# Two cross-attention and feed-forward layers with ternary and FP4-quantised weights

A Trainium2 kernel in raw Bass, and a series of changes to it. Each change is traced through the code, then its result is given.

The kernel takes eight groups of 512 rows, each as four tiles of 128, through a cross-attention and a ternary feed-forward layer and then a second cross-attention and a gated FP4 feed-forward layer. SP, Pool, ACT, DVE and PE each run their own program; `phase_a` walks through attention steps, and `phase_b` walks through slots in which the first feed-forward layer of one group is interleaved with the gated layer ("stage 4") of the group in front of it. PE works in eight PSUM banks: in stage 4 `gate_up` fills banks 4 and 5, the transposes of `hq` in `post` go through bank 6, and the down product goes to bank 7. ACT and DVE evacuate the banks, and SP stores `x3`. All order between engines comes from semaphores that are never reset: `want` waits for `g * per[name]` plus a count within the group.

## The inputs

The reference program's inputs, by name, type and shape:

~~~text
x: float32 [2, 2048, 512]
ctx_1024: float32 [2, 77, 512]
mask_BxS2_bf0: bool [2, 77]
g_xattn: float32 [2]
g_ffn: float32 [2]
L0_xattn_W: float32 [512, 512]
L0_xattn_b: float32 [512]
L0_ffn_w_up: float32 [2048, 512]
L0_ffn_w_down: float32 [512, 2048]
L1_xattn_Wq: float32 [512, 512]
L1_xattn_bq: float32 [512]
L1_xattn_Wkv: float32 [512, 1024]
L1_xattn_bkv: float32 [1024]
L1_xattn_Wout: float32 [512, 512]
L1_xattn_bout: float32 [512]
L1_ffn_gate_w: float32 [2048, 512]
L1_ffn_up_w: float32 [2048, 512]
L1_ffn_down_w: float32 [512, 2048]
L1_ffn_s_in: float32 [1]
L1_ffn_s_in_down: float32 [1]
~~~

## The kernel

This version passes the check below. Parts that the changes do not touch are left out, as marked.

~~~python
import numpy as np
import concourse.bass as bass
from concourse import mybir
from contextlib import ExitStack
F32, F16, BF16, F8 = mybir.dt.float32, mybir.dt.float16, mybir.dt.bfloat16, mybir.dt.float8e4
U8, U16, U32 = mybir.dt.uint8, mybir.dt.uint16, mybir.dt.uint32
ALU = mybir.AluOpType
ACT = mybir.ActivationFunctionType
AX = mybir.AxisListType
P = 128
B, S, D = 2, 2048, 512
M = 77
F = 2048
KD = D // P
KF = F // P
TILES = 4
T = TILES * P
GROUPS = B * S // T
HEADS, HD = 16, 32
HC = P // HD
NC = HEADS // HC
BLOCK = 16
PIECES = F * D // (P * F)
LN_EPS, RMS_EPS = 1e-5, 1e-8
FP4_MAX, FP8_MAX = 6.0, 448.0
SHRINK = 2.0 ** -14
ROUND8 = 1.5 * 2.0 ** 20
SLOT_UP, SLOT_DOWN = 0, KF
SLOT_SQ, SLOT_MS = KF + 2, KF + 3
SLOT_DOWN2 = [KF + 4 * (t + 1) for t in range(TILES)]
SLOT_NORM3 = SLOT_DOWN2[-1] + 1
SLOT_T3, SLOT_Q = SLOT_NORM3 + 1, SLOT_NORM3 + 2
SLOTS = SLOT_Q + NC + 1
SLOT_X4 = 8
TILE_AT = [9 + 6 * t for t in range(TILES)]
GU_AT = {TILE_AT[t] + n: 4 * t + n for t in range(TILES) for n in range(4)}
QUANT_PARTS = 5
QUANT_AT = {TILE_AT[t] + 4 + i: (t, q) for t in range(TILES) for i, q in enumerate(((0, 1, 2), (3, 4)))}
POST_AT = {TILE_AT[t] + (10 if t < TILES - 1 else 8): t for t in range(TILES)}
PREP_SLOTS = SLOT_NORM3
FP4_PIECES = [(n, i) for n in range(3) for i in range(PIECES)]
N_PARTS = QUANT_PARTS * len(FP4_PIECES)
PREP_AT = {s: [divmod(j, QUANT_PARTS) for j in range(N_PARTS * s // PREP_SLOTS, N_PARTS * (s + 1) // PREP_SLOTS)]
           for s in range(PREP_SLOTS)}
TURN_AT = {s: [m for m in range(2 * PIECES) if (m, QUANT_PARTS - 1) in PREP_AT[s]] for s in range(PREP_SLOTS)}
NORM1_AT = 2
START1 = (3, 4, 9, 10)
VAR2_AT = START1[-1] + 7
NORM2_AT = VAR2_AT + 2
T2_AT = [NORM2_AT + 1 + t for t in range(TILES)]
STEPS = max(TILES * NC + 10, T2_AT[-1] + 2)
DVE_STEPS = 128
RADD = bass.bass_isa.ReduceOp.add
RMAX = bass.bass_isa.ReduceOp.max
def build(nc, x, ctx_t, ctx_n, mask, gates, s_in_r, w0, w0_t, b0_c, w_up_t, w_dn_t, wq, bq_c, wkv, bk_c,
          bv_r, wout, bout_r, gate_w, up_w, down_w, out):
    with ExitStack() as ctx:
        def sb(name, shape, dt):
            return ctx.enter_context(nc.sbuf_tensor(name, shape, dt))
        w_up = sb("w_up", [P, KD, F], F8)
        w_dn = sb("w_dn", [P, KF, D], F8)
        w_gate = sb("w_gate", [P, KD, F], BF16)
        w_gup = sb("w_gup", [P, KD, F], BF16)
        w_down = sb("w_down", [P, KF, D], BF16)
        w_q = [sb(f"w_q{i}", [P, KD, D], F16) for i in range(2)]
        w_o = [sb(f"w_o{i}", [P, KD, D], F16) for i in range(2)]
        keys0 = [sb(f"keys0{i}", [P, KD, B, M], F16) for i in range(2)]
        vals0 = [sb(f"vals0{i}", [M, B, D], F16) for i in range(2)]
        keys1 = [sb(f"keys1{i}", [P, B, NC, HC, M], F16) for i in range(2)]
        vals1 = [sb(f"vals1{i}", [M, B, D], F16) for i in range(2)]
        row_one = sb("row_one", [P, P], F16)
# ... lines 72 to 75 left out
        ident = sb("ident", [P, P], F32)
        ident_b = sb("ident_b", [P, P], BF16)
        ones = sb("ones", [P, 1], F32)
        powers = sb("powers", [P, 2, TILES], F32)
        def cols(name, n):
            return sb(name, [P, n], F32)
# ... lines 82 to 100 left out
        def f32_at(at, n):
            return region[:, at:at + 2 * n].bitcast(F32)
# ... lines 103 to 126 left out
        rs3, rr3 = sb("rs3", [P, 2, HEADS], F32), cols("rr3", HEADS)
        hid = sb("hid", [P, F], F32)
        pair = sb("pair", [P, 2, F], F16)
        code, hq = pair[:, 0, :], pair[:, 1, :].bitcast(BF16)
        spare = pair[:, :, :].rearrange("p r f -> p (r f)").bitcast(F32)
        xqt = sb("xqt", [P, KD, T], BF16)
        hqt = sb("hqt", [P, KF, P], BF16)
        th = sb("th", [P, 2, D], F32)
        NB = F // BLOCK
        amax, sc, ex, sr = (cols(n, NB) for n in ("amax", "sc", "ex", "sr"))
        sc_b = sb("sc_b", [P, NB], BF16)
        kept = [w_down[:, 0:2, :].rearrange("p a d -> p (a d)")[:, 2 * NB * (m % 4):2 * NB * (m % 4 + 1)].bitcast(F32)
                if m < 4 else
                w_down[:, 2:4, :].rearrange("p a d -> p (a d)")[:, 2 * NB * (m % 4):2 * NB * (m % 4 + 1)].bitcast(F32)
                if m < 8 else
                hqt[:, :, :].rearrange("p a d -> p (a d)")[:, 2 * NB * (m % 4):2 * NB * (m % 4 + 1)].bitcast(F32)
                for m in range(len(FP4_PIECES))]
        piece_in = (hid[:, :], x3[:, :, :].rearrange("p t d -> p (t d)"))
        ct = xb[:, 0:2, :].rearrange("p a d -> p (a d)")[:, 0:KD * B * M].rearrange("p (k n) -> p k n", k=KD)
        et = g32[:, :, :].rearrange("p a d -> p (a d)")[:, 0:KD * B * M].rearrange("p (k n) -> p k n", k=KD)
        mask_b = xqt[0:1, 2, :].bitcast(U8)[:, 0:B * M].rearrange("p (b m) -> p b m", b=B)
        w0_s = stage_w[:, 0:2048].rearrange("p (k d) -> p k d", k=KD)
        w0t_s = stage_w[:, 2048:4096].rearrange("p (k d) -> p k d", k=KD)
        wkv_s = stage_w[:, 4096:8192].rearrange("p (k d) -> p k d", k=KD)
        hid_w = hid[:, :].rearrange("p (k d) -> p k d", k=KD)
        bank = [ctx.enter_context(nc.psum_tensor(f"bank{i}", [P, D], F32)) for i in range(8)]
        bank_b = [b[:, :].bitcast(BF16) for b in bank]
        names = ("pool_step pool_const dve_step dve_const loaded_small loaded_w0 loaded_kv loaded_q loaded_x "
                 "loaded_o loaded_up loaded_dn loaded_piece0 loaded_piece1 split ctx_psum ctx_done tern_part tern_done wsum_all "
                 "wmax_part wmax_all pe_passed dve_passed piece_read piece_codes wt_psum wt_done tanh_done").split()
        per = dict(xin=32, sdev=1, var1=1, var2=1, var3=1, var4=1, rstd1=1, rstd2=1, rstd3=1, rstd4=1,
                   xn1=4, xn2=4, xn3=4, tr1=4, tr2=4, tr3=4, xh1=4, xh2=4, xh3=4, xl1=4, xl2=4, xl3=4,
                   sc1=4, nm1=4, ex1=4, p1t=4, p1h=4, p1l=4, o1=4, x1=4,
                   up=16, g32=16, hh=16, hl=16, sq=15, acc=16, ssq=1, ms=1, rms=1, dn=4, x2=4,
                   qp=4, q32=4, qh=4, ql=4, sc3=16, nm3=16, p3=16, p3t=16, p3h=16,
                   p3l=16, o3=16, on3=4, ott=4, oth=4, otl=4, out3=4, x3=4,
                   xq=1, xqp=2, xqt=2, gu=16, th=16, hg=16, hid=16, hq=4, hqp=8, hqt=8, dn4=4,
                   out4=4, stored=32)
        sm = {n: ctx.enter_context(nc.semaphore("p_" + n)) for n in names}
        sg = {n: ctx.enter_context(nc.semaphore("g_" + n)) for n in per}
        def tile_at(n, lag):
            t, c = divmod(n - lag, NC)
            return t if c == NC - 1 and 0 <= t < TILES else None
        def tile1_at(n, lag):
            return START1.index(n - lag) if n - lag in START1 else None
        def want(eng, name, g, k=None):
            eng.wait_ge(sg[name], g * per[name] + (per[name] if k is None else k))
        x_g_ap = x.rearrange("b (g t p) d -> g b p t d", t=TILES // B, p=P)
        out_g_ap = out.rearrange("b (g t p) d -> g b p t d", t=TILES // B, p=P)
        block = ctx.enter_context(nc.Block())
        @block.sync
        def _(sp):
            def load(dst, src, name):
                sp.dma_start(dst, src).then_inc(sm[name], 16)
            def load_x(g):
                for b in range(B):
                    sp.dma_start(xin[:, 2 * b:2 * b + 2, :], x_g_ap[g, b]).then_inc(sg["xin"], 16)
            def chunks(w, k):
                return w.rearrange("(k p) d -> p k d", k=k)
            def load_piece(dst, n, i, m):
                name = f"loaded_piece{m % 2}"
                w = (gate_w, up_w, down_w)[n].rearrange("(p i) d -> p i d", i=BLOCK)
                if n < 2:
                    load(dst.rearrange("p (i d) -> p i d", i=4), w[:, 4 * i:4 * i + 4, :], name)
                else:
                    load(dst.rearrange("p (i d) -> p i d", i=BLOCK), w[:, :, i * P:(i + 1) * P], name)
# ... lines 193 to 209 left out
            sp.wait_ge(sm["split"], 2)
            for m, (n, i) in enumerate(FP4_PIECES):
                if m < 2:
                    sp.wait_ge(sm["ctx_done"], 3)
# ... lines 214 to 224 left out
            def store(g):
                for b in range(B):
                    want(sp, "out4", g, 2 * b + 2)
                    sp.dma_start(out_g_ap[g, b], x3[:, 2 * b:2 * b + 2, :]).then_inc(sg["stored"], 16)
# ... lines 229 to 236 left out
        def _(pool):
# ... lines 238 to 247 left out
            def root(stage, g):
                want(pool, f"var{stage}", g)
                s = 1 if stage == 4 else 0
                eng.tensor_tensor(rstd[:, s, :], ve[:, s, :], powers[:, 0, :], ALU.pow).then_inc(sg[f"rstd{stage}"], 1)
            def norms12(g):
                root(1, g)
                want(pool, "var2", g)
                eng.tensor_tensor(sdev[:, :], mv[:, 0, :, 1], powers[:, 1, :], ALU.pow).then_inc(sg["sdev"], 1)
                root(2, g)
            def phase_b(g, s4):
                for f in range(KF):
                    want(pool, "hh", g, f + 1)
                    eng.tensor_tensor(ht[1][:, f, :], g32[:, f % 2, :], ht[0][:, f, :], ALU.subtract).then_inc(sg["hl"], 1)
                    if f:
                        want(pool, "sq", g, f)
                        want(pool, "acc", g, f)
                        eng.tensor_tensor(acc[:, :], acc[:, :], sq[:, :], ALU.add).then_inc(sg["acc"], 1)
                    if f == 0 and s4 is not None:
                        root(4, s4)
                want(pool, "ms", g)
                eng.tensor_tensor(rms[:, :], ms[:, :], powers[:, 1, :], ALU.pow).then_inc(sg["rms"], 1)
                root(3, g)
# ... lines 270 to 278 left out
        def _(act):
            eng = nc.scalar
            act.wait_ge(sm["loaded_small"], 5 * 16)
            eng.activation(tg[:, :], gate_in[:, :], ACT.Tanh).then_inc(sm["tanh_done"], 1)
            for i, name in enumerate(("loaded_up", "loaded_dn")):
                act.wait_ge(sm[name], 16)
                eng.activation(w_gate[:, :, :].rearrange("p k f -> p (k f)"), stage_w, ACT.Abs,
                               accum_out=wsum[:, i:i + 1]).then_inc(sm["tern_part"], 1)
            def x_hi(stage, g, t):
                want(act, f"tr{stage}", g, t + 1)
                eng.activation(xt[0][:, :, t * P:(t + 1) * P],
                               bank[t % 2][:, :].rearrange("p (k t) -> p k t", k=KD),
                               ACT.Copy).then_inc(sg[f"xh{stage}"], 1)
            def stage1(g, n):
                if (u := tile1_at(n, 1)) is not None:
                    x_hi(1, g, u)
                if (u := tile1_at(n, 3)) is not None:
                    want(act, "nm1", g, u + 1)
                    eng.activation(p1[:, u % 2, :], bank[u % 2][:, 0:M], ACT.Exp, bias=nm1[:, u:u + 1],
                                   accum_out=rs1[:, u:u + 1]).then_inc(sg["ex1"], 1)
                if (u := tile1_at(n, 4)) is not None:
                    want(act, "p1t", g, u + 1)
                    eng.activation(pt1[0][:, u % 2, :], bank[u % 2][0:M, P:2 * P], ACT.Copy).then_inc(sg["p1h"], 1)
                if n - 1 in T2_AT:
                    x_hi(2, g, T2_AT.index(n - 1))
            def up(g, f, first):
                want(act, "up", g, f + 1)
                if f >= 2:
                    want(act, "hl", g, f - 1)
                eng.activation(g32[:, f % 2, :], bank[f % 2][:, :], ACT.Gelu).then_inc(sg["g32"], 1)
                eng.activation(ht[0][:, f, :], bank[f % 2][:, :], ACT.Gelu).then_inc(sg["hh"], 1)
                want(act, "g32", g, f + 1)
                if f == 0:
                    if not first:
                        want(act, "ssq", g - 1)
                    eng.activation(acc[:, :], g32[:, 0, :], ACT.Square).then_inc(sg["acc"], 1)
                else:
                    if f >= 2:
                        want(act, "acc", g, f)
                    eng.activation(sq[:, :], g32[:, f % 2, :], ACT.Square).then_inc(sg["sq"], 1)
            def x4_t(g):
                for h in range(2):
                    want(act, "xqp", g, h + 1)
                    eng.activation(xqt[:, :, h * 2 * P:(h + 1) * 2 * P],
                                   bank_b[6 + h].rearrange("p (k t) -> p k t", k=KD), ACT.Copy).then_inc(sg["xqt"], 1)
            def tanh4(g, u):
                want(act, "gu", g, u + 1)
                if u >= 2:
                    want(act, "hid", g, u - 1)
                eng.activation(th[:, u % 2, :], bank[4][:, :], ACT.Tanh, scale=half_cg[:, :]).then_inc(sg["th"], 1)
            def post(g, t):
                for h in range(2):
                    want(act, "hqp", g, 2 * t + h + 1)
                    if t and not h:
                        want(act, "dn4", g, t)
                    eng.activation(hqt[:, 8 * h:8 * h + 8, :], bank_b[6].rearrange("p (k t) -> p k t", k=8),
                                   ACT.Copy).then_inc(sg["hqt"], 1)
            def query(g, c):
                want(act, "qp", g, c + 1)
                if c >= 2:
                    want(act, "ql", g, c - 1)
                eng.activation(q32[:, c % 2, :], bank[2 + c % 2][:, :], ACT.Identity,
                               bias=bq[:, c:c + 1]).then_inc(sg["q32"], 1)
                eng.activation(qt[0][:, c, :], bank[2 + c % 2][:, :], ACT.Identity,
                               bias=bq[:, c:c + 1]).then_inc(sg["qh"], 1)
            def attend(g, n):
                if 2 <= n <= TILES * NC + 1:
                    m = n - 2
                    want(act, "p3t", g, m + 1)
                    if m >= 2:
                        want(act, "o3", g, m - 1)
                    eng.activation(pt3[0][0:M, m % 2], bank[6 + m % 2][0:M, :].rearrange("p (h t) -> p h t", h=HC),
                                   ACT.Copy).then_inc(sg["p3h"], 1)
                if n < TILES * NC:
                    want(act, "nm3", g, n + 1)
                    if n >= 2:
                        want(act, "p3t", g, n - 1)
                    t, c = divmod(n, NC)
                    for j in range(HC):
                        h = HC * c + j
                        last = eng.activation(p3[:, n % 2, j, :], bank[4 + n % 2][:, j * M:(j + 1) * M], ACT.Exp,
                                              bias=nm3[:, n % 2, j:j + 1], accum_out=rs3[:, t % 2, h:h + 1])
                    last.then_inc(sg["p3"], 1)
                t = tile_at(n, 6)
                if t is not None:
                    want(act, "ott", g, t + 1)
                    if t:
                        want(act, "out3", g, t)
                    eng.activation(ot[0], bank[3][:, :].rearrange("p (k t) -> p k t", k=KD),
                                   ACT.Copy).then_inc(sg["oth"], 1)
            def turn(m):
                n, i = divmod(m, PIECES)
                for h in range(2):
                    act.wait_ge(sm["wt_psum"], 2 * m + h + 1)
                    c = 4 * i + 2 * h
                    eng.activation((w_gate, w_gup)[n][:, :, c * P:(c + 2) * P],
                                   bank_b[6 + h].rearrange("p (k t) -> p k t", k=KD), ACT.Copy).then_inc(sm["wt_done"], 1)
            def phase_a(g3, g1):
                for n in range(STEPS):
                    if g1 is not None:
                        stage1(g1, n)
                    if g3 is not None:
                        attend(g3, n)
            def phase_b(g, s4):
                for s in range(SLOTS):
                    if s < KF:
                        up(g, s, s4 is None)
                    if s == SLOT_T3:
                        for t in range(TILES):
                            x_hi(3, g, t)
                    if SLOT_Q <= s < SLOT_Q + NC:
                        query(g, s - SLOT_Q)
                    if s4 is None:
                        for m in TURN_AT.get(s, []):
                            turn(m)
                    else:
                        if s == SLOT_X4:
                            x4_t(s4)
                        if s in GU_AT:
                            tanh4(s4, GU_AT[s])
                        if s in POST_AT:
                            post(s4, POST_AT[s])
# ... lines 401 to 414 left out
        def _(dve):
            eng = nc.vector
            steps = [0, 0]
            def done(ins):
                steps[1] += 1
                ins.then_inc(sm["dve_step"], 1)
            def settle():
                dve.wait_ge(sm["dve_step"], steps[0] + steps[1])
            def split(hi, lo, src):
                done(eng.tensor_copy(hi, src))
                settle()
                done(eng.tensor_tensor(lo, src, hi, ALU.subtract))
# ... lines 427 to 441 left out
            settle()
            eng.memset(th[0:1, 0, 0:1], 0.0).then_inc(sm["ctx_done"], 1)
            dve.wait_ge(sm["ctx_psum"], 2)
            dve.wait_ge(sm["loaded_kv"], 5 * 16)
# ... lines 446 to 469 left out
            settle()
            eng.memset(th[0:1, 0, 0:1], 0.0).then_inc(sm["ctx_done"], 1)
            dve.wait_ge(sm["ctx_psum"], 3)
            for c in range(KD):
# ... lines 474 to 480 left out
            settle()
            eng.memset(th[0:1, 0, 0:1], 0.0).then_inc(sm["ctx_done"], 1)
            dve.wait_ge(sm["loaded_q"], 16)
            done(eng.tensor_copy(w_q[0][:, :, :], hid_w))
# ... lines 485 to 504 left out
            def tile_stats(stage, g, src, t):
                done(eng.bn_stats(stats[:, 1 if stage == 4 else 0, t, :], src[:, t, :]))
            def norm_stats(stage, g):
                s = 1 if stage == 4 else 0
                settle()
                dve.sem_inc(sm["dve_passed"])
                for t in range(TILES):
                    done(eng.bn_aggr(mv[:, s, t, :], stats[:, s, t, :]))
                settle()
                eng.tensor_scalar(ve[:, s, :], mv[:, s, :, 1], LN_EPS, None, ALU.add).then_inc(sg[f"var{stage}"], 1)
# ... lines 515 to 531 left out
            def x_lo(stage, g, t):
                want(dve, f"xh{stage}", g, t + 1)
                sl = slice(t * P, (t + 1) * P)
                eng.tensor_tensor(xt[1][:, :, sl], bank[t % 2][:, :].rearrange("p (k t) -> p k t", k=KD),
                                  xt[0][:, :, sl], ALU.subtract).then_inc(sg[f"xl{stage}"], 1)
# ... lines 537 to 573 left out
            def mean_square(g):
                want(dve, "ssq", g)
                eng.tensor_scalar(ms[:, :], bank[0][:, 0:TILES], 1.0 / F, None, ALU.mult).then_inc(sg["ms"], 1)
                want(dve, "rms", g)
                done(eng.tensor_scalar(rr2[:, :], rms[:, :], RMS_EPS, None, ALU.add))
                settle()
                done(eng.reciprocal(rr2[:, :], rr2[:, :]))
                settle()
                done(eng.tensor_scalar(rr2[:, :], rr2[:, :], tg[:, 2:3], None, ALU.mult))
                settle()
            def down2(g, t):
                want(dve, "dn", g, t + 1)
                eng.scalar_tensor_tensor(xb[:, t, :], bank[2 + t % 2][:, :], rr2[:, t:t + 1], xin[:, t, :],
                                         ALU.mult, ALU.add).then_inc(sg["x2"], 1)
            def quantise(kind, src, scale, gain, parts, last, piece=None):
# ... lines 589 to 631 left out
                if 3 in parts:
                    settle()
                    top = FP4_MAX * SHRINK
                    ins = eng.tensor_scalar(first, tops, top, -top, ALU.min, ALU.max)
                    if piece is not None:
                        ins.then_inc(sm["piece_read"], 1)
# ... lines 638 to 644 left out
                if 4 in parts:
                    settle()
                    if kind in "hd":
                        out = res if kind == "d" else hq.rearrange("p (j b) -> p j b", j=BLOCK)
                        eng.tensor_tensor(out, code.rearrange("p (j b) -> p j b", j=BLOCK),
                                          sc_b[:, :].unsqueeze(1).to_broadcast([P, BLOCK, NB]), ALU.mult).then_inc(last, 1)
                    else:
                        for t in range(4):
                            c3, h3 = (a[:, t * D:(t + 1) * D].rearrange("p (j b) -> p j b", j=BLOCK) for a in (code, hq))
                            s = sc_b[:, t * 32:(t + 1) * 32].unsqueeze(1).to_broadcast([P, BLOCK, 32])
                            ins = eng.tensor_tensor(h3, c3, s, ALU.mult)
                            if t == 3:
                                ins.then_inc(last, 1)
                            else:
                                done(ins)
            def x4(g):
                want(dve, "rstd4", g)
                for t in range(TILES):
                    done(eng.tensor_scalar(hid[:, t * D:(t + 1) * D].rearrange("p (j b) -> p b j", j=BLOCK),
                                           x3[:, t, :].rearrange("p (b j) -> p b j", j=BLOCK),
                                           mv[:, 1, t, 0:1], rstd[:, 1, t:t + 1], ALU.subtract, ALU.mult))
                settle()
            def hidden(g, u):
                n = u % 4
                want(dve, "th", g, u + 1)
                eng.scalar_tensor_tensor(th[:, u % 2, :], th[:, u % 2, :], 1.0, bank[4][:, :], ALU.add,
                                         ALU.mult).then_inc(sg["hg"], 1)
                want(dve, "hg", g, u + 1)
                eng.tensor_tensor(hid[:, n * D:(n + 1) * D], th[:, u % 2, :], bank[5][:, :], ALU.mult).then_inc(sg["hid"], 1)
            def quant4(g, t, parts):
                want(dve, "hid", g, 4 * t + 4)
                if QUANT_PARTS - 1 in parts:
                    if t:
                        want(dve, "hqp", g, 2 * t)
                    else:
                        want(dve, "xqp", g)
                quantise("h", hid[:, :], h_sc[:, :], h_g[:, :], parts, sg["hq"])
            def out4(g, t):
                want(dve, "dn4", g, t + 1)
                eng.scalar_tensor_tensor(x3[:, t, :], bank[7][:, :], kd[:, :], x3[:, t, :], ALU.mult,
                                         ALU.add).then_inc(sg["out4"], 1)
            def prepare(m, q):
                n, i = FP4_PIECES[m]
                if q == 0:
                    j = len(FP4_PIECES) + m
                    dve.wait_ge(sm[f"loaded_piece{m % 2}"], 16 * (j // 2 + 1))
                if q == QUANT_PARTS - 1 and 0 < m < 2 * PIECES:
                    dve.wait_ge(sm["wt_psum"], 2 * m)
                quantise("w" if n < 2 else "d", piece_in[m % 2], wsc[:, n:n + 1], wg[:, n:n + 1], [q],
                         sm["piece_codes"], m)
            def attend(g, n):
                t = tile_at(n, 5)
                if t is not None:
                    want(dve, "o3", g, NC * t + NC)
                    if t:
                        want(dve, "ott", g, t)
                    eng.tensor_tensor(on3[:, :].rearrange("p (h e) -> p h e", h=HEADS),
                                      bank[2][:, :].rearrange("p (h e) -> p h e", h=HEADS),
                                      rr3[:, :].unsqueeze(2).to_broadcast([P, HEADS, HD]),
                                      ALU.mult).then_inc(sg["on3"], 1)
                if n < TILES * NC:
                    want(dve, "sc3", g, n + 1)
                    eng.tensor_reduce(nm3[:, n % 2, :], bank[4 + n % 2][:, 0:HC * M].rearrange("p (h m) -> p h m", h=HC),
                                      AX.X, ALU.max, negate=True).then_inc(sg["nm3"], 1)
                if 3 <= n <= TILES * NC + 2:
                    m = n - 3
                    want(dve, "p3h", g, m + 1)
# ... lines 712 to 714 left out
                if t is not None:
                    want(dve, "p3", g, NC * t + NC)
                    done(eng.reciprocal(rr3[:, :], rs3[:, t % 2, :]))
                    settle()
# ... lines 719 to 732 left out
            def phase_a(g3, g1):
                for n in range(STEPS):
                    if g3 is not None:
                        attend(g3, n)
                    if g1 is not None:
                        stage1(g1, n)
            def stage4_in(g):
                norm_stats(4, g)
                x4(g)
                quantise("x", hid[:, :], x_sc[:, :], x_g[:, :], range(QUANT_PARTS), sg["xq"])
            def phase_b(g, s4):
                if s4 is not None:
                    stage4_in(s4)
                for s in range(SLOTS):
                    if s == SLOT_MS:
                        mean_square(g)
                    if s in SLOT_DOWN2:
                        t = SLOT_DOWN2.index(s)
                        down2(g, t)
                        want(dve, "x2", g, t + 1)
                        tile_stats(3, g, xb, t)
                        if t == TILES - 1:
                            norm_stats(3, g)
                    if s == SLOT_NORM3:
                        norm(3, g, xb)
                    if s == SLOT_T3:
                        for t in range(TILES):
                            x_lo(3, g, t)
                    if SLOT_Q < s <= SLOT_Q + NC:
                        c = s - SLOT_Q - 1
                        want(dve, "qh", g, c + 1)
                        eng.tensor_tensor(qt[1][:, c, :], q32[:, c % 2, :], qt[0][:, c, :],
                                          ALU.subtract).then_inc(sg["ql"], 1)
                    if s4 is None:
                        for m, q in PREP_AT.get(s, []):
                            prepare(m, q)
                    else:
                        if s in GU_AT:
                            hidden(s4, GU_AT[s])
                        if s in QUANT_AT:
                            t, q = QUANT_AT[s]
                            quant4(s4, t, q)
                        if s - 1 in POST_AT:
                            out4(s4, POST_AT[s - 1])
            for m, (n, i) in enumerate(FP4_PIECES):
                dve.wait_ge(sm[f"loaded_piece{m % 2}"], 16 * (m // 2 + 1))
                if n < 2:
                    eng.tensor_reduce(kept[m].rearrange("p (t b) -> p t b", t=4),
                                      piece_in[m % 2].rearrange("p (t b j) -> p t b j", t=4, j=BLOCK),
                                      AX.X, ALU.max, apply_absolute_value=True).then_inc(sm["wmax_part"], 1)
                else:
                    eng.tensor_reduce(kept[m], piece_in[m % 2].rearrange("p (j b) -> p b j", j=BLOCK),
                                      AX.X, ALU.max, apply_absolute_value=True).then_inc(sm["wmax_part"], 1)
            dve.wait_ge(sm["wmax_part"], len(FP4_PIECES))
            for m, (n, i) in enumerate(FP4_PIECES):
                done(eng.tensor_reduce(part[:, n, i:i + 1], kept[m], AX.X, ALU.max))
            settle()
            eng.tensor_reduce(wmax[:, :], part[:, :, :], AX.X, ALU.max).then_inc(sm["wmax_all"], 1)
            dve.wait_ge(sm["wsum_all"], 3)
            def scalar(out, a, b, op, c=None, op1=None):
                done(eng.tensor_scalar(out, a, b, c, op, op1) if op1 is not None else eng.tensor_scalar(out, a, b, None, op))
                settle()
# ... lines 795 to 832 left out
        def _(pe):
            mm, tr = nc.tensor.matmul, nc.tensor.transpose
            def product(out, pairs):
                for n, (lhs, rhs) in enumerate(pairs):
                    last = mm(out, lhs, rhs, start=(n == 0), stop=(n == len(pairs) - 1))
                return last
# ... lines 839 to 857 left out
            def x_t(stage, g, t):
                want(pe, f"xn{stage}", g, t + 1)
                if t >= 2:
                    want(pe, *(("x1", g, t - 1) if stage == 1 else (f"xl{stage}", g, t - 1)))
                elif stage == 2:
                    want(pe, "x1", g, t + 3)
                elif stage == 3:
                    want(pe, *(("ms", g) if t == 0 else ("hh", g)))
                for k in range(KD):
                    last = tr(bank[t % 2][:, k * P:(k + 1) * P], xn[:, t, k * P:(k + 1) * P], ident[:, :])
                last.then_inc(sg[f"tr{stage}"], 1)
            def stage1(g, n):
                if (u := tile1_at(n, 2)) is not None:
# ... lines 871 to 878 left out
                if (u := tile1_at(n, 3)) is not None:
                    want(pe, "ex1", g, u + 1)
                    tr(bank[u % 2][0:M, P:2 * P], p1[:, u % 2, :], ident[:, :]).then_inc(sg["p1t"], 1)
                if (u := tile1_at(n, 5)) is not None:
                    b = u // 2
# ... lines 884 to 891 left out
            def up(g, f):
                if f < 2:
                    want(pe, "xl2", g)
                else:
                    want(pe, "hh", g, f - 1)
                pe.sem_inc(sm["pe_passed"])
                fs = slice(f * P, (f + 1) * P)
                product(bank[f % 2][:, :], [(w_up[:, k, fs], xt[i][:, k, :]) for k in range(KD)
                                            for i in range(2)]).then_inc(sg["up"], 1)
            def squares(g):
                want(pe, "acc", g)
                want(pe, "hh", g, 15)
                for t in range(TILES):
                    last = mm(bank[0][:, t:t + 1], acc[:, t * P:(t + 1) * P], ones[:, :], start=True, stop=True)
                last.then_inc(sg["ssq"], 1)
            def down(g, t, q, first):
                if q == 0:
                    want(pe, "hl", g)
                    if t >= 2:
                        want(pe, "x2", g, t - 1)
                    elif not first:
                        want(pe, *(("on3", g - 1) if t == 0 else ("x3", g - 1)))
                    pe.sem_inc(sm["pe_passed"])
                for f in range(4 * q, 4 * q + 4):
                    for i in range(2):
                        last = mm(bank[2 + t % 2][:, :], ht[i][:, f, t * P:(t + 1) * P], w_dn[:, f, :],
                                  start=(f == 0 and i == 0), stop=(f == KF - 1 and i == 1))
                if q == 3:
                    last.then_inc(sg["dn"], 1)
            def x4_t(g):
                want(pe, "xq", g)
                want(pe, "p3l", g)
                for h in range(2):
                    for k in range(KD):
                        for t in range(2):
                            last = tr(bank_b[6 + h][:, (2 * k + t) * P:(2 * k + t + 1) * P],
                                      hq[:, (2 * h + t) * D + k * P:(2 * h + t) * D + (k + 1) * P], ident_b[:, :])
                    last.then_inc(sg["xqp"], 1)
            def gate_up(g, u):
                t, n = divmod(u, 4)
                if u == 0:
                    want(pe, "xqt", g)
                    want(pe, "p3", g)
                else:
                    want(pe, "hid", g, u)
                sl, ns = slice(t * P, (t + 1) * P), slice(n * D, (n + 1) * D)
                for i, w in enumerate((w_gate, w_gup)):
                    last = product(bank[4 + i][:, :], [(xqt[:, k, sl], w[:, k, ns]) for k in range(KD)])
                last.then_inc(sg["gu"], 1)
            def post(g, t):
                want(pe, "hq", g, t + 1)
                for h in range(2):
                    if t or h:
                        want(pe, "hqt", g, 2 * t + h)
                    else:
                        want(pe, "xqt", g)
                    for k in range(8):
                        last = tr(bank_b[6][:, k * P:(k + 1) * P], hq[:, (8 * h + k) * P:(8 * h + k + 1) * P], ident_b[:, :])
                    last.then_inc(sg["hqp"], 1)
                want(pe, "hqt", g, 2 * t + 2)
                if t:
                    want(pe, "out4", g, t)
                product(bank[7][:, :], [(hqt[:, k, :], w_down[:, k, :]) for k in range(KF)]).then_inc(sg["dn4"], 1)
            def query(g, c):
                if c >= 2:
                    want(pe, "qh", g, c - 1)
                else:
                    want(pe, "x2", g, c + 3)
                cs = slice(c * P, (c + 1) * P)
                product(bank[2 + c % 2][:, :],
                        [pr for k in range(KD) for pr in ((w_q[0][:, k, cs], xt[0][:, k, :]),
                                                          (w_q[0][:, k, cs], xt[1][:, k, :]),
                                                          (w_q[1][:, k, cs], xt[0][:, k, :]))]).then_inc(sg["qp"], 1)
            def attend(g, n):
                if n < TILES * NC:
                    t, c = divmod(n, NC)
                    b = t // 2
                    if n == 0:
                        want(pe, "ql", g)
                    if n >= 2:
                        want(pe, "p3", g, n - 1)
                    else:
                        want(pe, "hid", g - 1)
                    sl = slice(t * P, (t + 1) * P)
                    k_hi, k_lo = (a[:, b, c].rearrange("p h m -> p (h m)") for a in keys1)
                    product(bank[4 + n % 2][:, 0:HC * M],
                            [(qt[0][:, c, sl], k_hi), (qt[0][:, c, sl], k_lo), (qt[1][:, c, sl], k_hi),
                             (row_one_b[:, :], mrow[:, b].rearrange("p h m -> p (h m)"))]).then_inc(sg["sc3"], 1)
                if 4 <= n <= TILES * NC + 3:
                    m = n - 4
                    t, c = divmod(m, NC)
                    b = t // 2
                    want(pe, "p3l", g, m + 1)
# ... lines 985 to 992 left out
                    last.then_inc(sg["o3"], 1)
                if 2 <= n <= TILES * NC + 1:
                    m = n - 2
                    want(pe, "p3", g, m + 1)
                    if m >= 2:
                        want(pe, "p3l", g, m - 1)
                    else:
                        want(pe, *(("hqt", g - 1) if m == 0 else ("out4", g - 1)))
                    for j in range(HC):
                        last = tr(bank[6 + m % 2][0:M, j * P:(j + 1) * P], p3[:, m % 2, j, :], ident[:, :])
# ... lines 1003 to 1019 left out
            def turn(m):
                pe.wait_ge(sm["piece_codes"], m + 1)
                for h in range(2):
                    if m:
                        pe.wait_ge(sm["wt_done"], 2 * m + h - 1)
                    for k in range(KD):
                        for t in range(2):
                            at = (2 * h + t) * D + k * P
                            last = tr(bank_b[6 + h][:, (2 * k + t) * P:(2 * k + t + 1) * P], hq[:, at:at + P], ident_b[:, :])
                    last.then_inc(sm["wt_psum"], 1)
            def phase_a(g3, g1):
                for n in range(STEPS):
                    if g3 is not None:
                        attend(g3, n)
                    if g1 is not None:
                        stage1(g1, n)
            def phase_b(g, s4):
                for s in range(SLOTS):
                    if s < SLOT_DOWN:
                        up(g, s)
                    elif s < SLOT_DOWN + 4 * TILES:
                        down(g, *divmod(s - SLOT_DOWN, 4), s4 is None)
                    if s == SLOT_SQ:
                        squares(g)
                    if s == SLOT_T3:
                        for t in range(TILES):
                            x_t(3, g, t)
                    if SLOT_Q <= s < SLOT_Q + NC:
                        if s == SLOT_Q:
                            want(pe, "xl3", g)
                        query(g, s - SLOT_Q)
                    if s4 is None:
                        for m in TURN_AT.get(s, []):
                            turn(m)
                    else:
                        if s == SLOT_X4:
                            x4_t(s4)
                        if s in GU_AT:
                            gate_up(s4, GU_AT[s])
                        if s in POST_AT:
                            post(s4, POST_AT[s])
            phase_a(None, 0)
            phase_b(0, None)
            pe.wait_ge(sm["piece_codes"], len(FP4_PIECES))
            pe.wait_ge(sm["wt_done"], 4 * PIECES)
            with pe.Fori(0, GROUPS - 1) as g:
                phase_a(g, g + 1)
                phase_b(g + 1, g)
            g = GROUPS - 1
            phase_a(g, None)
            x4_t(g)
            for u in range(4 * TILES):
                if u % 4 == 2 and u > 4:
                    post(g, u // 4 - 1)
                gate_up(g, u)
            post(g, TILES - 1)
def kernel(x, ctx_1024, mask_BxS2_bf0, g_xattn, g_ffn, L0_xattn_W, L0_xattn_b, L0_ffn_w_up, L0_ffn_w_down,
           L1_xattn_Wq, L1_xattn_bq, L1_xattn_Wkv, L1_xattn_bkv, L1_xattn_Wout, L1_xattn_bout,
           L1_ffn_gate_w, L1_ffn_up_w, L1_ffn_down_w, L1_ffn_s_in, L1_ffn_s_in_down):
    import concourse.bacc as bacc
    from concourse.bass_utils import run_bass_kernel_spmd
    def rows(a, n):
        return np.broadcast_to(a, (n,) + a.shape)
    def by_chunk(a):
        return a.reshape(KD, P).T
    ctx_1024 = np.asarray(ctx_1024)
    bkv = np.asarray(L1_xattn_bkv)
    arrays = dict(
        x=x, ctx_t=ctx_1024.transpose(2, 0, 1), ctx_n=ctx_1024.transpose(1, 0, 2),
        mask=np.asarray(mask_BxS2_bf0)[None],
        gates=rows(np.concatenate([np.asarray(g_xattn), np.asarray(g_ffn)]), P),
        s_in_r=rows(np.concatenate([np.asarray(L1_ffn_s_in), np.asarray(L1_ffn_s_in_down)]), P),
        w0=L0_xattn_W, w0_t=np.asarray(L0_xattn_W).T, b0_c=by_chunk(np.asarray(L0_xattn_b)),
        w_up_t=np.asarray(L0_ffn_w_up).T, w_dn_t=np.asarray(L0_ffn_w_down).T,
        wq=L1_xattn_Wq, bq_c=by_chunk(np.asarray(L1_xattn_bq)),
        wkv=L1_xattn_Wkv, bk_c=by_chunk(bkv[:D]), bv_r=rows(bkv[D:], M),
        wout=L1_xattn_Wout, bout_r=rows(np.asarray(L1_xattn_bout), 2),
        gate_w=L1_ffn_gate_w, up_w=L1_ffn_up_w, down_w=np.asarray(L1_ffn_down_w).T)
    nc = bacc.Bacc("TRN2", target_bir_lowering=False, num_devices=1)
    ins, args = {}, {}
    for name, a in arrays.items():
        a = np.ascontiguousarray(a)
        ins[f"in_{name}"] = a
        args[name] = nc.dram_tensor(f"in_{name}", a.shape, mybir.dt.from_np(a.dtype), kind="ExternalInput").ap()
    out = nc.dram_tensor("out_x", (B, S, D), F32, kind="ExternalOutput").ap()
    build(nc, **args, out=out)
    return run_bass_kernel_spmd(nc, [ins], core_ids=[0]).results[0]["out_x"]
~~~

## The check

Each version is built for the chip and then run in the instruction-level simulator with its race detector on. The run must end, and the outputs must be finite and agree with the reference within bounds. A version can fail by a data race (a PSUM bank conflict among them), a semaphore race, a deadlock, NaN or inf, wrong values, a read of memory that it has not written, or a refusal by the build. The simulator fills memory that was never written with NaN and refuses most reads of bytes that still belong to an earlier tile.

## Change 1, to the kernel above

~~~diff
--- before.py
+++ after.py
@@ -32,11 +32,11 @@
 SLOT_T3, SLOT_Q = SLOT_NORM3 + 1, SLOT_NORM3 + 2
 SLOTS = SLOT_Q + NC + 1
 SLOT_X4 = 8
-TILE_AT = [9 + 6 * t for t in range(TILES)]
+TILE_AT = [9 + 7 * t for t in range(TILES)]
 GU_AT = {TILE_AT[t] + n: 4 * t + n for t in range(TILES) for n in range(4)}
 QUANT_PARTS = 5
 QUANT_AT = {TILE_AT[t] + 4 + i: (t, q) for t in range(TILES) for i, q in enumerate(((0, 1, 2), (3, 4)))}
-POST_AT = {TILE_AT[t] + (10 if t < TILES - 1 else 8): t for t in range(TILES)}
+POST_AT = {TILE_AT[t] + (11 if t < TILES - 1 else 8): t for t in range(TILES)}
 PREP_SLOTS = SLOT_NORM3
 FP4_PIECES = [(n, i) for n in range(3) for i in range(PIECES)]
 N_PARTS = QUANT_PARTS * len(FP4_PIECES)
~~~

The change spaces the stage-4 tiles seven slots apart instead of six in `TILE_AT` and moves `post` of all but the last tile one slot later after its tile's start. Two things are to be checked: whether every `out4` slot, including the one after the last `POST_AT` key, lies below `SLOTS`, and whether each `hqp` wait in `quant4` is met by a `post` that can proceed without DVE's later work.

With a spacing of 7, `TILE_AT` is 9, 16, 23, 30 and the keys of `POST_AT` are 20, 27, 34, 38. `phase_b` runs `range(SLOTS)`, and `SLOTS = SLOT_Q + NC + 1` is 35 + 4 + 1 = 40. DVE's test `s - 1 in POST_AT` puts `out4` in slots 21, 28, 35 and 39. All four lie below 40, so every group that passes through `phase_b` as `s4` gets its four `out4` increments.

`QUANT_AT` puts parts 3 and 4 in slots 14, 21, 28, 35. For tiles 1 to 3, `quant4` waits there for `hqp` 2, 4, 6, which `post` of the preceding tile gives in PE slots 20, 27, 34. Those calls need `hq` 1, 2, 3 from DVE slots 14, 21, 28, and `hqt` from ACT's `post` in their own slot or the preceding tile's. Tiles 1 and 2 also need `out4` 1 and 2 before their products, from DVE slots 21 and 28. On PE's way there, each `gate_up` after the first waits only for `hid` of the preceding `hidden`, and what `down` and `x_t` want from DVE is issued in their own slot or before it.

The last `post`, slot 38, needs `hq` 4 and `out4` 3, both from DVE slot 35. Every wait points to earlier work.

Verdict: it passes the check.

Result: the version passed the check.

## Change 2, to the kernel above

~~~diff
--- before.py
+++ after.py
@@ -36,7 +36,8 @@
 GU_AT = {TILE_AT[t] + n: 4 * t + n for t in range(TILES) for n in range(4)}
 QUANT_PARTS = 5
 QUANT_AT = {TILE_AT[t] + 4 + i: (t, q) for t in range(TILES) for i, q in enumerate(((0, 1, 2), (3, 4)))}
-POST_AT = {TILE_AT[t] + (10 if t < TILES - 1 else 8): t for t in range(TILES)}
+POST_AT = {TILE_AT[t] + (11 if t < TILES - 1 else 8): t for t in range(TILES)}
+SLOTS = max([SLOT_Q + NC] + [s + 2 for s in POST_AT]) + 1
 PREP_SLOTS = SLOT_NORM3
 FP4_PIECES = [(n, i) for n in range(3) for i in range(PIECES)]
 N_PARTS = QUANT_PARTS * len(FP4_PIECES)
@@ -160,7 +161,7 @@
                    up=16, g32=16, hh=16, hl=16, sq=15, acc=16, ssq=1, ms=1, rms=1, dn=4, x2=4,
                    qp=4, q32=4, qh=4, ql=4, sc3=16, nm3=16, p3=16, p3t=16, p3h=16,
                    p3l=16, o3=16, on3=4, ott=4, oth=4, otl=4, out3=4, x3=4,
-                   xq=1, xqp=2, xqt=2, gu=16, th=16, hg=16, hid=16, hq=4, hqp=8, hqt=8, dn4=4,
+                   xq=1, xqp=2, xqt=2, gu=16, th=16, gate=16, hg=16, hid=16, hq=4, hqp=8, hqt=8, dn4=4,
                    out4=4, stored=32)
         sm = {n: ctx.enter_context(nc.semaphore("p_" + n)) for n in names}
         sg = {n: ctx.enter_context(nc.semaphore("g_" + n)) for n in per}
@@ -322,7 +323,7 @@
                     eng.activation(xqt[:, :, h * 2 * P:(h + 1) * 2 * P],
                                    bank_b[6 + h].rearrange("p (k t) -> p k t", k=KD), ACT.Copy).then_inc(sg["xqt"], 1)
             def tanh4(g, u):
-                want(act, "gu", g, u + 1)
+                want(act, "gate", g, u + 1)
                 if u >= 2:
                     want(act, "hid", g, u - 1)
                 eng.activation(th[:, u % 2, :], bank[4][:, :], ACT.Tanh, scale=half_cg[:, :]).then_inc(sg["th"], 1)
@@ -331,7 +332,7 @@
                     want(act, "hqp", g, 2 * t + h + 1)
                     if t and not h:
                         want(act, "dn4", g, t)
-                    eng.activation(hqt[:, 8 * h:8 * h + 8, :], bank_b[6].rearrange("p (k t) -> p k t", k=8),
+                    eng.activation(hqt[:, 8 * h:8 * h + 8, :], bank_b[6 + h].rearrange("p (k t) -> p k t", k=8),
                                    ACT.Copy).then_inc(sg["hqt"], 1)
             def query(g, c):
                 want(act, "qp", g, c + 1)
@@ -670,6 +671,7 @@
                 eng.scalar_tensor_tensor(th[:, u % 2, :], th[:, u % 2, :], 1.0, bank[4][:, :], ALU.add,
                                          ALU.mult).then_inc(sg["hg"], 1)
                 want(dve, "hg", g, u + 1)
+                want(dve, "gu", g, u + 1)
                 eng.tensor_tensor(hid[:, n * D:(n + 1) * D], th[:, u % 2, :], bank[5][:, :], ALU.mult).then_inc(sg["hid"], 1)
             def quant4(g, t, parts):
                 want(dve, "hid", g, 4 * t + 4)
@@ -772,8 +774,8 @@
                         if s in QUANT_AT:
                             t, q = QUANT_AT[s]
                             quant4(s4, t, q)
-                        if s - 1 in POST_AT:
-                            out4(s4, POST_AT[s - 1])
+                        if s - 2 in POST_AT:
+                            out4(s4, POST_AT[s - 2])
             for m, (n, i) in enumerate(FP4_PIECES):
                 dve.wait_ge(sm[f"loaded_piece{m % 2}"], 16 * (m // 2 + 1))
                 if n < 2:
@@ -929,28 +931,24 @@
                     last.then_inc(sg["xqp"], 1)
             def gate_up(g, u):
                 t, n = divmod(u, 4)
-                if u == 0:
-                    want(pe, "xqt", g)
-                    want(pe, "p3", g)
-                else:
-                    want(pe, "hid", g, u)
                 sl, ns = slice(t * P, (t + 1) * P), slice(n * D, (n + 1) * D)
-                for i, w in enumerate((w_gate, w_gup)):
+                for i, (w, read) in enumerate(((w_gate, "hg"), (w_gup, "hid"))):
+                    if u:
+                        want(pe, read, g, u)
+                    elif i == 0:
+                        want(pe, "xqt", g)
+                        want(pe, "p3", g)
                     last = product(bank[4 + i][:, :], [(xqt[:, k, sl], w[:, k, ns]) for k in range(KD)])
-                last.then_inc(sg["gu"], 1)
-            def post(g, t):
+                    last.then_inc(sg["gate" if i == 0 else "gu"], 1)
+            def turn4(g, t):
                 want(pe, "hq", g, t + 1)
+                want(pe, *(("out4", g, t) if t else ("xqt", g)))
                 for h in range(2):
-                    if t or h:
-                        want(pe, "hqt", g, 2 * t + h)
-                    else:
-                        want(pe, "xqt", g)
                     for k in range(8):
-                        last = tr(bank_b[6][:, k * P:(k + 1) * P], hq[:, (8 * h + k) * P:(8 * h + k + 1) * P], ident_b[:, :])
+                        last = tr(bank_b[6 + h][:, k * P:(k + 1) * P], hq[:, (8 * h + k) * P:(8 * h + k + 1) * P], ident_b[:, :])
                     last.then_inc(sg["hqp"], 1)
+            def down4(g, t):
                 want(pe, "hqt", g, 2 * t + 2)
-                if t:
-                    want(pe, "out4", g, t)
                 product(bank[7][:, :], [(hqt[:, k, :], w_down[:, k, :]) for k in range(KF)]).then_inc(sg["dn4"], 1)
             def query(g, c):
                 if c >= 2:
@@ -1057,7 +1055,9 @@
                         if s in GU_AT:
                             gate_up(s4, GU_AT[s])
                         if s in POST_AT:
-                            post(s4, POST_AT[s])
+                            turn4(s4, POST_AT[s])
+                        if s - 1 in POST_AT:
+                            down4(s4, POST_AT[s - 1])
             phase_a(None, 0)
             phase_b(0, None)
             pe.wait_ge(sm["piece_codes"], len(FP4_PIECES))
@@ -1070,9 +1070,11 @@
             x4_t(g)
             for u in range(4 * TILES):
                 if u % 4 == 2 and u > 4:
-                    post(g, u // 4 - 1)
+                    turn4(g, u // 4 - 1)
+                    down4(g, u // 4 - 1)
                 gate_up(g, u)
-            post(g, TILES - 1)
+            turn4(g, TILES - 1)
+            down4(g, TILES - 1)
 def kernel(x, ctx_1024, mask_BxS2_bf0, g_xattn, g_ffn, L0_xattn_W, L0_xattn_b, L0_ffn_w_up, L0_ffn_w_down,
            L1_xattn_Wq, L1_xattn_bq, L1_xattn_Wkv, L1_xattn_bkv, L1_xattn_Wout, L1_xattn_bout,
            L1_ffn_gate_w, L1_ffn_up_w, L1_ffn_down_w, L1_ffn_s_in, L1_ffn_s_in_down):
~~~

The change signals the gate product through a new `gate` semaphore, splits `post` on PE into `turn4` and `down4`, and spreads the `hq` transposes over banks 6 and 7. Two things are to be checked: whether `gate_up` overwrites `bank[4]` and `bank[5]` only after their last readers, and whether `bank[7]` passes from transposes to product to `out4` without overlap or a circular wait.

In `gate_up`, `want(pe, read, g, u)` waits for `hg` u before the product into `bank[4]` and for `hid` u before the one into `bank[5]`. `bank[4]` is read by `tanh4` and then by the first instruction of `hidden`, which waits for `th` and increments `hg`; so `hg` u covers both reads. `bank[5]` is read only by the second, which increments `hid`. For u = 0, `p3` in full covers the attention's Exp reads of both banks. Each read follows its product: `tanh4` waits for `gate` u + 1, the `bank[5]` read for `gu` u + 1.

ACT's `post` copies `bank_b[6 + h]` and increments `hqt`; `down4` waits for `hqt` 2t + 2 before its product overwrites `bank[7]`. `out4` waits for `dn4`, and the next `turn4` waits for that `out4`; the first `turn4` waits for `xqt`, which ACT increments on its copies out of banks 6 and 7.

With `TILE_AT` at 9, 15, 21, 27, `turn4` is in slots 20, 26, 32, 35, `down4` in 21, 27, 33, 36, `out4` in 22, 28, 34, 37, below `SLOTS` = 40. `quant4` writes `hq` in slots 14, 20, 26, 32, waiting for `hqp` of `turn4` in slots 20, 26, 32. No circle closes.

Verdict: it passes the check.

Result: the version passed the check.

## Change 3, on top of change 2

~~~diff
--- before.py
+++ after.py
@@ -30,9 +30,8 @@
 SLOT_DOWN2 = [KF + 4 * (t + 1) for t in range(TILES)]
 SLOT_NORM3 = SLOT_DOWN2[-1] + 1
 SLOT_T3, SLOT_Q = SLOT_NORM3 + 1, SLOT_NORM3 + 2
-SLOTS = SLOT_Q + NC + 1
 SLOT_X4 = 8
-TILE_AT = [9 + 6 * t for t in range(TILES)]
+TILE_AT = [9 + 7 * t for t in range(TILES)]
 GU_AT = {TILE_AT[t] + n: 4 * t + n for t in range(TILES) for n in range(4)}
 QUANT_PARTS = 5
 QUANT_AT = {TILE_AT[t] + 4 + i: (t, q) for t in range(TILES) for i, q in enumerate(((0, 1, 2), (3, 4)))}
@@ -774,8 +773,8 @@
                         if s in QUANT_AT:
                             t, q = QUANT_AT[s]
                             quant4(s4, t, q)
-                        if s - 2 in POST_AT:
-                            out4(s4, POST_AT[s - 2])
+                        if s - 1 in POST_AT:
+                            out4(s4, POST_AT[s - 1])
             for m, (n, i) in enumerate(FP4_PIECES):
                 dve.wait_ge(sm[f"loaded_piece{m % 2}"], 16 * (m // 2 + 1))
                 if n < 2:
~~~

The change removes the first `SLOTS` definition, spaces the tiles seven slots apart in `TILE_AT`, and issues `out4` one slot after `turn4`, in `down4`'s slot. Two things are to be checked: whether the `dn4` wait in `out4` is always met by a `down4` that needs nothing DVE issues later, and whether `SLOTS` is defined before every use and covers the last `down4` and `out4`.

`POST_AT` is now 20, 27, 34, 38. PE runs `turn4` there and `down4` in 21, 28, 35, 39; DVE runs `out4` in those same slots, after `quant4`. `down4` waits only for `hqt` 2t + 2 from ACT's `post`, one slot earlier, which needs `hqp` from `turn4` and the preceding `dn4`. `turn4` of tiles 1 to 3 needs `hq` 2, 3, 4 and `out4` 1, 2, 3, all issued by DVE in slots 21, 28, 35, ahead of PE's 27, 34, 38.

Other PE work ahead of `down4` also looks back: in slot 28 `down` wants `x2` 2 from DVE slot 24, and in slot 35 `query` wants `xl3` from slot 34 and `x2` 3 from slot 28. In slot 39 PE has only `down4`. So each `dn4` wait is met without later DVE work.

The remaining `SLOTS` stands after `POST_AT`. The module lines above it do not read it; its readers are the `range(SLOTS)` loops inside `build`, which run after the module is loaded. Its value is max(39, 22, 29, 36, 40) + 1 = 41, and the last `down4` and `out4` are in slot 39.

Verdict: it passes the check.

Result: the version passed the check.

## Change 4, on top of change 2

~~~diff
--- before.py
+++ after.py
@@ -30,9 +30,8 @@
 SLOT_DOWN2 = [KF + 4 * (t + 1) for t in range(TILES)]
 SLOT_NORM3 = SLOT_DOWN2[-1] + 1
 SLOT_T3, SLOT_Q = SLOT_NORM3 + 1, SLOT_NORM3 + 2
-SLOTS = SLOT_Q + NC + 1
 SLOT_X4 = 8
-TILE_AT = [9 + 6 * t for t in range(TILES)]
+TILE_AT = [9 + 7 * t for t in range(TILES)]
 GU_AT = {TILE_AT[t] + n: 4 * t + n for t in range(TILES) for n in range(4)}
 QUANT_PARTS = 5
 QUANT_AT = {TILE_AT[t] + 4 + i: (t, q) for t in range(TILES) for i, q in enumerate(((0, 1, 2), (3, 4)))}
@@ -332,7 +331,7 @@
                     want(act, "hqp", g, 2 * t + h + 1)
                     if t and not h:
                         want(act, "dn4", g, t)
-                    eng.activation(hqt[:, 8 * h:8 * h + 8, :], bank_b[6 + h].rearrange("p (k t) -> p k t", k=8),
+                    eng.activation(hqt[:, 8 * h:8 * h + 8, :], bank_b[6].rearrange("p (k t) -> p k t", k=8),
                                    ACT.Copy).then_inc(sg["hqt"], 1)
             def query(g, c):
                 want(act, "qp", g, c + 1)
~~~

The change removes the first `SLOTS` definition, spaces the tiles seven slots apart in `TILE_AT`, and has ACT's `post` read `bank_b[6]` for both halves of `hqt`. Two things are to be checked: whether the remaining `SLOTS` covers the last `down4` and `out4`, and whether each half that `post` copies is read from the bank into which `turn4` transposed that half of `hq`.

With `TILE_AT` at 9, 16, 23, 30, `POST_AT` is 20, 27, 34, 38. The remaining `SLOTS` is max(39, 22, 29, 36, 40) + 1 = 41, so slots run to 40. `down4` falls in 21, 28, 35, 39 and `out4`, at `s - 2`, in 22, 29, 36, 40. All of them are reached.

`turn4` writes `bank_b[6 + h][:, k * P:(k + 1) * P]` from chunk `8 * h + k` of `hq`: chunks 0 to 7 go to bank 6 and chunks 8 to 15 to bank 7. ACT's `post` fills `hqt[:, 8 * h:8 * h + 8, :]` from `bank_b[6]` for both h. For h = 1 it waits for `hqp` 2t + 2, but bank 6 still holds chunks 0 to 7, since the next `turn4` waits for `out4`. So `hqt[:, 8:16, :]` becomes a second copy of the first half.

The accesses are ordered and the data finite, so nothing stops the run. `down4` then pairs `hqt[:, k, :]` with `w_down[:, k, :]`: for k = 8 to 15, half of the 2048-long sum, the activations belong to other columns. `out4` adds this into `x3` for every tile, and the stored output is wrong.

Verdict: it gives wrong values.

Result: the version gave wrong values.

~~~text
output 0 (2, 2048, 512): relative error 5.267e-02 (under 2e-2 is asked for); farthest at (0, 123, 391): -2.5225155353546143 for 5.4969282150268555
~~~

## Change 5, on top of change 2

~~~diff
--- before.py
+++ after.py
@@ -30,9 +30,8 @@
 SLOT_DOWN2 = [KF + 4 * (t + 1) for t in range(TILES)]
 SLOT_NORM3 = SLOT_DOWN2[-1] + 1
 SLOT_T3, SLOT_Q = SLOT_NORM3 + 1, SLOT_NORM3 + 2
-SLOTS = SLOT_Q + NC + 1
 SLOT_X4 = 8
-TILE_AT = [9 + 6 * t for t in range(TILES)]
+TILE_AT = [9 + 7 * t for t in range(TILES)]
 GU_AT = {TILE_AT[t] + n: 4 * t + n for t in range(TILES) for n in range(4)}
 QUANT_PARTS = 5
 QUANT_AT = {TILE_AT[t] + 4 + i: (t, q) for t in range(TILES) for i, q in enumerate(((0, 1, 2), (3, 4)))}
@@ -671,7 +670,6 @@
                 eng.scalar_tensor_tensor(th[:, u % 2, :], th[:, u % 2, :], 1.0, bank[4][:, :], ALU.add,
                                          ALU.mult).then_inc(sg["hg"], 1)
                 want(dve, "hg", g, u + 1)
-                want(dve, "gu", g, u + 1)
                 eng.tensor_tensor(hid[:, n * D:(n + 1) * D], th[:, u % 2, :], bank[5][:, :], ALU.mult).then_inc(sg["hid"], 1)
             def quant4(g, t, parts):
                 want(dve, "hid", g, 4 * t + 4)
~~~

The change removes the first `SLOTS` definition, spaces the tiles seven slots apart in `TILE_AT`, and drops DVE's `gu` wait in `hidden`. Two things are to be checked: whether the `th` and `hg` waits left in `hidden` order its read of `bank[5]` after the `w_gup` product, and whether the remaining `SLOTS` covers the last tile's `turn4`, `down4` and `out4`.

`gate_up` issues four matmuls into `bank[4]`, the last incrementing `gate`, then four into `bank[5]`, the last incrementing `gu`. `tanh4` waits for `gate` u + 1 and increments `th`. `hidden` waits for `th` u + 1, reads `bank[4]` and increments `hg`; it then waits for `hg` u + 1, its own engine's count, and reads `bank[5]`.

So DVE's knowledge of PE comes through `th` and ends at the matmul that carried `gate`. The TensorE page of the Trainium skill says that matmuls complete in program order, so `gate` covers everything before it and nothing after it. The four `w_gup` matmuls come after it. From the first `hidden` on, DVE's multiply may read `bank[5]` while PE is still writing it: a partial sum, and two engines in one bank and quadrant, which the PSUM page calls a collision that the hardware does not arbitrate.

The slots are in order: `POST_AT` is 20, 27, 34, 38 and `SLOTS` is 40 + 1 = 41, so the last `turn4`, `down4` and `out4`, in 38, 39 and 40, are reached. The unordered read of `bank[5]` decides.

Verdict: it fails with a data race.

Result: the version failed with a data race.

~~~text
PsumBankConflict: PSUM bank conflict (core 0): DVE READ(bank5) and the earlier PE WRITE(bank5) both use PSUM bank 5, partitions 0-31, and nothing orders them: the earlier instruction is PE instruction #1204 and engine DVE is only synchronized with PE instructions through #1200. Two engines may not access one 2048-byte PSUM bank within the same 32-partition quadrant at the same time, reads included and whether or not their bytes overlap (here partitions 0-127 on PE and 0-127 on DVE): the bank is one single-ported RAM per partition and the hardware does not arbitrate. On trn2 the NEFF runs to completion and NRT reports TRAINIUM_NC_ERROR_TYPE_PSUM_COLLISION (NRT_EXEC_COMPLETED_WITH_ERR, code 1004), a colliding read can return corrupted data and a colliding Activation or DVE write is mostly dropped; measured for every pairing of a PE write, an Activation read or write and a DVE read or write in one block, clean across quadrants and across banks. Order the two with a semaphore wait, or put them on different banks. (neuron-cc's scheduler fences such pairs, in a pass concourse does not run; Tile serializes the accesses to each PSUM bank.)
[cut]
~~~

## Change 6, on top of change 1

~~~diff
--- before.py
+++ after.py
@@ -36,7 +36,7 @@
 GU_AT = {TILE_AT[t] + n: 4 * t + n for t in range(TILES) for n in range(4)}
 QUANT_PARTS = 5
 QUANT_AT = {TILE_AT[t] + 4 + i: (t, q) for t in range(TILES) for i, q in enumerate(((0, 1, 2), (3, 4)))}
-POST_AT = {TILE_AT[t] + (11 if t < TILES - 1 else 8): t for t in range(TILES)}
+POST_AT = {TILE_AT[t] + (10 if t < TILES - 1 else 8): t for t in range(TILES)}
 PREP_SLOTS = SLOT_NORM3
 FP4_PIECES = [(n, i) for n in range(3) for i in range(PIECES)]
 N_PARTS = QUANT_PARTS * len(FP4_PIECES)
~~~

The change moves `post` of all but the last tile one slot earlier, into the slot of the next tile's last `gate_up`, with tiles still seven slots apart. Two things are to be checked: whether `gate_up`, `tanh4`, `hidden` and `post` sharing a slot leave no circular wait among PE, ACT and DVE, and whether `hq` holds the tile's finished codes until both `post` transposes have read them.

`POST_AT` is now 19, 26, 33, 38, and `gate_up` of tiles 1 to 3 runs in slots 16 to 19, 23 to 26, 30 to 33. In slot 19 PE issues `gate_up` with u = 7 first, on `hid` 7 from DVE slot 18, then `post`. ACT issues `tanh4` first, on `gu` 8 and `hid` 6, then its `post`, which trades `hqp` and `hqt` with PE. DVE's `hidden` waits for `th` 8 and its own `hg`. None of the three needs `post`, and `post` needs `hq` 1 from DVE slot 14.

In slots 26 and 33, `post` needs `hq` 2 and 3 from DVE slots 21 and 28, and `out4` 1 and 2 from slots 20 and 27. The last, slot 38, needs `hq` 4 and `out4` 3 from slots 35 and 34. No circle forms; the last `out4` is in slot 39, below 40.

Part 4 of `quantise` writes `hq` and increments the `hq` semaphore on that instruction, and `post` waits for `hq` t + 1. The next tile's part 4, in slots 21, 28, 35, is issued after `want(dve, "hqp", g, 2 * t)`: 2, 4, 6, which count both transposes of the preceding tile. The codes are read before they are replaced.

Verdict: it passes the check.

Result: the version passed the check.
